# A change to a kernel

A Trainium2 kernel in raw Bass. Each change is traced through the code before it is run; then its result is given, and at the end why.

## The inputs

From the reference program:

~~~python
kernel_name = 'mk_decoder_preln_d2_seqx_r8_8fcdd1'
~~~

The reference program's inputs, by name, type and shape:

~~~text
x: float32 [2, 256, 512]
ctx_4096: float32 [2, 512, 512]
L0_xattn_x1_scale: float32 [1]
L0_xattn_x1_zp: float32 [1]
L0_xattn_x2_scale: float32 [1]
L0_xattn_x2_zp: float32 [1]
L0_ffn_w_gate: float32 [1376, 512]
L0_ffn_w_up: float32 [1376, 512]
L0_ffn_w_down: float32 [512, 1376]
L1_attn_freqs_cos: float32 [1, 64]
L1_attn_freqs_sin: float32 [1, 64]
L1_attn_wq: float32 [4096, 512]
L1_attn_wk: float32 [1024, 512]
L1_attn_wv: float32 [1024, 512]
L1_attn_wo: float32 [512, 4096]
L1_attn_k_cache: float32 [128, 32, 8, 128]
L1_attn_v_cache: float32 [128, 32, 8, 128]
L1_attn_block_idx: int32 [16]
L1_xattn_Wq: float32 [1536, 512]
L1_xattn_Wk: float32 [384, 512]
L1_xattn_Wv: float32 [384, 512]
L1_xattn_Wo: float32 [512, 1536]
L1_ffn_gate_w: float32 [512, 8]
L1_ffn_expert_w: float32 [8, 512, 512]
~~~

## The kernel

This version passes the check below. Parts that the changes do not touch are left out, as marked.

~~~python
from contextlib import ExitStack
import numpy as np
import concourse.bass as bass
from concourse import mybir
F32, BF16, U32, I32 = mybir.dt.float32, mybir.dt.bfloat16, mybir.dt.uint32, mybir.dt.int32
F8, FR = mybir.dt.float8e4, mybir.dt.float32r
ALU, ACT, AX = mybir.AluOpType, mybir.ActivationFunctionType, mybir.AxisListType
P = 128
B, S, D = 2, 256, 512
TOK = B * S
RT = TOK // P
KT = D // P
CTX = 512
TOPK = int(np.log(D))
LAGS = TOPK - 1
HALF = D // 2 + 1
MX = 32
INTER = 1376
IT = -(-INTER // P)
IP = IT * P
ROUND = 1.5 * 2.0 ** 23
EXPONENT = 0x7F800000
# ... lines 23 to 37 left out
def decoder_kernel(nc, x, ctx, ctx_t, qscale, wgu, wd, dft, idft, nyq, freqs, wq1, wk1, wv1, wo1,
                   kcache, vcache, block_idx, wq2, wk2, wv2, wo2, gate_w, expert_w, out):
    es = ExitStack()
    with es:
        def sb(name, shape, dt=F32):
            return es.enter_context(nc.sbuf_tensor(name, shape, dt))
# ... lines 44 to 46 left out
        h_base = nc.sbuf_base
        H = sb("H", [P, RT, D])
        ht_base = nc.sbuf_base
        HT = sb("HT", [P, KT, TOK])
        base2 = nc.sbuf_base
        arena2 = sb("arena2", [P, B * KEYS * KV2 + B * KK * KV2 * HD2])
        identf = sb("identf", [P, P])
# ... lines 54 to 59 stand in the diff
        var_eps = sb("var_eps", [P, RT])
        rstd = sb("rstd", [P, RT])
        qs = sb("qs", [P, 4])
        inv_s = sb("inv_s", [P, 2])
        s12 = sb("s12", [P, 1])
        dz = sb("dz", [P, 2])
        dzs = sb("dzs", [P, 2])
# ... lines 67 to 73 left out
        top_at = sb("top_at", [P, RT, 8], U32)
# ... lines 75 to 77 left out
        tapoff = sb("tapoff", [P, RT, LAGS], U32)
        blkamax = sb("blkamax", [P, IP // MX])
        blkinv = sb("blkinv", [P, IP // MX])
        blkscale = sb("blkscale", [P, IP // MX])
# ... lines 82 to 96 left out
        arena = sb("arena", [P, ARENA // 4])
        def parts_at(name, address, n, rows=P):
            return nc.alloc_sbuf_tensor_at(name, [rows, n], FR, offset=address)[:, :].bitcast(F32)
        def at(offset, n, dt=F32):
            size = 2 if dt == BF16 else 1 if dt == F8 else 4
            v = arena[:, offset // 4:offset // 4 + -(-n * size // 4)]
            return v if dt == F32 else v.bitcast(dt)
# ... lines 104 to 121 left out
        G = [at(offset, LAGS * D).rearrange("p (i f) -> p i f", i=LAGS) for offset in (23808, 38144, 0, 11520)]
# ... lines 123 to 134 left out
        WV2 = at(73728, KT * KV2 * HD2).rearrange("p (k c) -> p k c", k=KT)
        WN2 = HT[:].rearrange("p k t -> p (k t)")[:, 0:IP]
        idle = EV0[:, 0, CTX // P:KK, :].rearrange("p k c -> p (k c)")
        blk2 = idle[:, 0:4 * (IP // MX)].rearrange("p (i b) -> p i b", i=4)
        parts = idle[:, 4 * (IP // MX):4 * (IP // MX) + RT * D // 8].rearrange("p (r b) -> p r b", r=RT)
        blkinvs = (blkinv[:], blk2[:, 0], blk2[:, 1])
        blkscales = (blkscale[:], blk2[:, 2], blk2[:, 3])
# ... lines 142 to 147 stand in the diff
        EWK = at(94208, KT * KV2 * HD2).rearrange("p (k c) -> p k c", k=KT)
        EWV = at(100352, KT * KV2 * HD2).rearrange("p (k c) -> p k c", k=KT)
        CN = at(34048, 1024).rearrange("p (k f) -> p k f", k=2)
        HQT = at(34048, 2048, BF16).rearrange("p (k t) -> p k t", k=KT)
        CSD = at(38144, 1024).rearrange("p (b f) -> p b f", b=B)
        SG = at(38144, IP)
        I8 = at(43776, IP, F8)
        IQ = at(45184, IP, BF16)
        HQ = at(94208, 2048, BF16).rearrange("p (r f) -> p r f", r=RT)
        IQT = at(98304, IP, BF16).rearrange("p (k t) -> p k t", k=IT)
        H8 = at(101120, D, F8)
        WGU = at(106688, KT * 2 * IP, BF16).rearrange("p (k c) -> p k c", k=KT)
        WD = at(106688 + KT * 2 * IP * 2, IT * D, BF16).rearrange("p (k o) -> p k o", k=IT)
# ... lines 161 to 181 left out
        def bank(n):
            return PS[:, n, :]
        def bankb(n):
            return PS[:, n, :].bitcast(BF16)
        SC = [PS[:, 0:2, :].rearrange("p a n -> p (a n)"), PS[:, 2:4, :].rearrange("p a n -> p (a n)")]
        B_PT, B_OT, B_MISC = (4, 5), 6, 7
        Y_BANKS = (7, 6, 7, 6)
# ... lines 189 to 195 stand in the diff
            consts ident rowbase_done iota_done pool_chain dve_chain
# ... lines 197 to 203 stand in the diff
            sc_ready nmax_ready exp_done rsum_ready pn_ready pt_psum pt_out1 pt_out0 ot_psum ot_ev
            y_psum y_added
            lg_psum lg_diff lg_exp me_psum me_added""".split()
        s = {n: sem(n) for n in names}
        wq_in = [sem(f"wq_in{j}") for j in range(GH)]
        tap_in = [sem(f"tap_in{r}") for r in range(RT)]
        h2 = nc.dram_tensor("h2", (TOK, 2 * D), F32, kind="Internal").ap()
        ek_dram = nc.dram_tensor("ek_dram", (HD2, KV2 * B, CTX), F32, kind="Internal").ap()
        ev_dram = nc.dram_tensor("ev_dram", (P, B, CTX // P * KV2 * HD2), F32, kind="Internal").ap()
        v_dram = nc.dram_tensor("v_dram", (KEYS, KV1 * HD1), F32, kind="Internal").ap()
# ... lines 214 to 223 stand in the diff
            return 2 * GH * G - GH + j + 1
        def o_weights(g, last):
            return 2 * GH * g + (2 if last else 3) * GH
        WQ_SPLIT = {0: 0, 3: 1, 6: 2, 9: 3}
        WO_SPLIT = {10: 0, 11: 1, 12: 2, 13: 3}
        def tap_diagonal(r, k):
# ... lines 230 to 234 left out
        def blocks(ap, n):
            return ap.rearrange("p (b e) -> p b e", e=MX)
        def spread(ap, nb):
            return ap[:, 0:nb].unsqueeze(2).broadcast_to([P, nb, MX])
        block = es.enter_context(nc.Block())
        @block.sync
        def _(sp):
            sp.dma_start(X[:], x.rearrange("(r p) f -> p r f", p=P)).then_inc(s["x_in"], 16)
# ... lines 243 to 251 stand in the diff
                    src = wgu[c * 2 * P:(c + 1) * 2 * P, :].rearrange("(t p) f -> p t f", p=P)
                    dst = dst.rearrange("p (t f) -> p t f", t=2)
                else:
                    src = wd[(c - NCH) * P:(c - NCH + 1) * P, :]
                sp.dma_start(dst, src).then_inc(s[f"wx_in{c % 2}"], 16)
            load_chunk(0)
            load_chunk(1)
            sp.dma_start(CN, ctx[0, 0:2 * P, :].rearrange("(k p) f -> p k f", p=P)).then_inc(s["ctxn_in"], 16)
# ... lines 260 to 267 left out
            sp.wait_ge(s["h_ready"], RT)
            for c in range(2):
                sp.dma_start(h2[:, c * D:(c + 1) * D].rearrange("(r p) f -> p r f", p=P), H[:])\
                  .then_inc(s["h2_out"], 16)
            for n in range(1, 4):
                load_chunk(n + 1)
# ... lines 274 to 283 stand in the diff
            sp.dma_start(ev_dram, EV0[:, :, 0:CTX // P, :].rearrange("p b k c -> p b (k c)")).then_inc(s["spilled"], 16)
            sp.wait_ge(s["bidx_in"], 16)
            sp.wait_ge(s["tap_psum"], RT)
            def blocks_in(copy):
                for q in range(P // BLK):
                    with sp.Fori(0, NSEL * BLK // P) as t:
# ... lines 290 to 298 left out
            sp.wait_ge(s["wt_psum"], NCH + 2 * (D // P))
            sp.wait_ge(s["ectx_psum"], 16)
# ... lines 301 to 368 left out
                sp.wait_ge(s["me_added"], RT * (NEXP - 1) + r + 1)
                sp.dma_start(out[r * P:(r + 1) * P, :], X[:, r, :]).then_inc(s["out_done"], 16)
            sp.wait_ge(s["out_done"], 16 * RT)
        @block.gpsimd
        def _(pool):
            pool.memset(identf[:], 0.0).then_inc(s["pool_chain"], 1)
# ... lines 375 to 380 stand in the diff
                                   pattern=[[-1, P]], channel_multiplier=1).then_inc(s["ident"], 1)
# ... lines 382 to 388 stand in the diff
                        pool.wait_ge(s["ln_centred"], RT * stage + 2 * r - 3)
                        pool.tensor_tensor(H[:, r, :], H[:, r, :], H[:, r, :], ALU.mult).then_inc(s["ln_squared_p"], 1)
# ... lines 391 to 430 stand in the diff
                pool.tensor_tensor(fr(lo), raw, hi, ALU.subtract).then_inc(s["w_ready"], 1)
            layer_norm(1)
            layer_norm(2)
            for b in range(0, NSEL, 4):
                pool.wait_ge(s["kch_ready"], b // 4 + 1)
                pool.tensor_tensor(fr(KCL[:, b:b + 4]), KC[:, b:b + 4], KCH[:, b:b + 4], ALU.subtract)\
# ... lines 437 to 440 left out
            def attention(first, groups, hd):
                def group(g, gg, first_group=False, last=False):
                    for u in range(UNITS):
                        pool.wait_ge(s["rsum_ready"], UNITS * gg + u + 1)
                        pool.tensor_tensor(PR[:, u % 4, :], PR[:, u % 4, :],
                                           rsum[:, u % 4:u % 4 + 1].broadcast_to([P, KEYS]),
                                           ALU.mult).then_inc(s["pn_ready"], 1)
                        if first == 0 and u == (6 if first_group else 4):
                            pool.wait_ge(s["v_hi"], gg + 1)
                            pool.tensor_tensor(fr(VSL), VS1, VSH, ALU.subtract).then_inc(s["v_ready"], 1)
# ... lines 451 to 457 left out
                        if u - 2 in WQ_SPLIT and not last:
# ... lines 459 to 461 left out
                        if u - 2 in WO_SPLIT:
                            j = WO_SPLIT[u - 2]
                            weight_lo(o_weights(gg, last) - GH + j + 1, WOL[0:hd, j], WO[0:hd, j], WOH[0:hd, j])
# ... lines 465 to 467 left out
                group(groups - 1, first + groups - 1, last=True)
# ... lines 469 to 477 left out
        def _(act):
# ... lines 479 to 490 left out
            def context_step(n):
                act.wait_ge(s["ectx_psum"], n + 1)
                b, m = divmod(n, 8)
                if m < 4:
                    o, i = EK0[:, m, b, 0:CTX], bank(6 + n % 2)[0:HD2, :]
                else:
                    o, i = EV0[:, b, m - 4, :], bank(6 + n % 2)[:, 0:KV2 * HD2]
                act.activation(o, i, ACT.Copy).then_inc(s["ectx_ev"], 1)
            def weight_step(w):
                act.wait_ge(s["wt_psum"], w + 1)
                if w < NCH:
                    act.activation(WGU[:, :, w * 2 * P:(w + 1) * 2 * P],
                                   bankb(4 + w % 2).rearrange("p (k c) -> p k c", k=KT), ACT.Copy)\
                       .then_inc(s["wt_ev"], 1)
                else:
                    d, part = divmod(w - NCH, 2)
                    k0, k1 = (0, 8) if part == 0 else (8, IT)
                    act.activation(WD[:, k0:k1, d * P:(d + 1) * P],
                                   bankb(4 + w % 2)[:, 0:(k1 - k0) * P].rearrange("p (k c) -> p k c", c=P),
                                   ACT.Copy).then_inc(s["wt_ev"], 1)
            def tap_diagonals(r):
                if r == 0:
                    act.wait_ge(s["tapw_ready"], 1)
                    act.wait_ge(s["ident"], 1)
                    act.wait_ge(s["cn_used"], 4)
                if r >= 2:
                    act.wait_ge(s["tap_psum"], r - 1)
# ... lines 518 to 536 stand in the diff
                               ACT.Copy).then_inc(s[ready], 1)
            for r in range(RT):
                quantised_out(r, r, "at_psum", "at_ready")
            quantised_out(0, 6, "hqt_psum", "hqt_ready")
            def gate_tanh(r):
                act.wait_ge(s["gu_psum"], r + 1)
                if r:
                    act.wait_ge(s["sg_free"], r)
                act.activation(SG, PS[:, 0:3, :].rearrange("p a n -> p (a n)")[:, 0:IP], ACT.Tanh, scale=0.5)\
                   .then_inc(s["tanh_ready"], 1)
            def inner_transposed(r):
                for part, (k0, k1) in enumerate(((0, 8), (8, IT))):
# ... lines 549 to 565 left out
            def rope_cos(n, table):
                act.wait_ge(s["q_psum"], n + 1)
                act.wait_ge(s["q_raw"], n)
                act.activation(QTMP, bank(B_MISC), ACT.Copy, scale=table[:, 0:1]).then_inc(s["q_cos"], 1)
            def attention(first, groups, rotated, hd, new_values_out):
                def queries_out(G, j):
# ... lines 572 to 574 left out
                    else:
                        act.wait_ge(s["q_psum"], n + 1)
                        act.activation(QT[0:hd, j, :], bank(B_MISC)[0:hd, :], ACT.Copy,
                                       scale=float(hd) ** -0.5).then_inc(s["q_raw"], 1)
# ... lines 579 to 581 left out
                def exps(U, slot, pair):
                    act.wait_ge(s["nmax_ready"], U + 1)
                    act.activation(PR[:, slot, :], SC[pair][:, 0:KEYS], ACT.Exp, bias=nmax[:, slot:slot + 1],
                                   accum_out=psum_exp[:, slot:slot + 1]).then_inc(s["exp_done"], 1)
                def group(g, tail, last):
                    for u in range(UNITS):
# ... lines 588 to 609 left out
                        if u in Q_OUT and not last:
# ... lines 611 to 613 left out
                        if not (last and u >= UNITS - 2):
# ... lines 615 to 618 left out
                        if u in WQ_SPLIT and not last:
# ... lines 620 to 636 left out
            for n in range(KPAIRS + GH):
# ... lines 638 to 640 left out
                act.activation(QTMP, bank(4 + n % 4), ACT.Copy,
                               scale=(rope_k if n < KPAIRS else rope_q)[:, 0:1]).then_inc(s["q_cos"], 1)
# ... lines 643 to 661 left out
            for j in range(GH):
                act.wait_ge(s["q_psum"], KPAIRS + NH1 + j + 1)
                act.activation(QT[0:HD2, j, :], bank(4 + j)[0:HD2, :], ACT.Copy, scale=float(HD2) ** -0.5)\
# ... lines 665 to 683 left out
        def _(dve):
            chain = [0]
            def step(ins):
                chain[0] += 1
                ins.then_inc(s["dve_chain"], 1)
                dve.wait_ge(s["dve_chain"], chain[0])
            def layer_norm(stage):
                if stage < 3:
                    def summed(out):
                        step(dve.tensor_reduce(parts2[:], parts.rearrange("p r (b e) -> p r b e", e=8),
                                               AX.X, ALU.add))
                        step(dve.tensor_reduce(out, parts2[:], AX.X, ALU.add))
                    for r in range(RT):
                        ins = dve.tensor_reduce(parts[:, r, :], X[:, r, :].rearrange("p (b e) -> p b e", e=8),
                                                AX.X, ALU.add)
                    step(ins)
                    summed(mean_var[:, :, 0])
                    step(dve.tensor_scalar(mean_var[:, :, 0], mean_var[:, :, 0], 1.0 / D, None, ALU.mult))
                    for r in (2, 0, 3, 1):
                        dve.tensor_scalar(H[:, r, :], X[:, r, :], mean_var[:, r, 0:1], None, ALU.subtract)\
                           .then_inc(s["ln_centred"], 1)
                    for r in range(2):
                        dve.wait_ge(s["ln_centred"], RT * stage + 2 * (r + 1))
                        dve.tensor_tensor(H[:, r, :], H[:, r, :], H[:, r, :], ALU.mult).then_inc(s["ln_squared_d"], 1)
                    for r in range(RT):
# ... lines 709 to 712 left out
                        ins = dve.tensor_reduce(parts[:, r, :], H[:, r, :].rearrange("p (b e) -> p b e", e=8),
                                                AX.X, ALU.add)
                    step(ins)
                    summed(var_eps[:])
                    dve.tensor_scalar(var_eps[:], var_eps[:], 1.0 / D, 1e-5, ALU.mult, ALU.add)\
                       .then_inc(s["ln_var"], 1)
                else:
# ... lines 720 to 723 left out
                    dve.tensor_scalar(var_eps[:], mean_var[:, :, 1], 1e-5, None, ALU.add).then_inc(s["ln_var"], 1)
                dve.wait_ge(s["ln_rstd"], stage + 1)
                for r in range(RT):
                    dve.tensor_scalar(H[:, r, :], X[:, r, :], mean_var[:, r, 0:1], rstd[:, r:r + 1],
                                      ALU.subtract, ALU.mult).then_inc(s["h_ready"], 1)
            def transposed(i):
                for k in (1, 3):
                    dve.wait_ge(s["ht_psum"], KT * i + k + 1)
                    dve.tensor_copy(HT[:, k, :], bank(k)).then_inc(s["ht_dve"], 1)
                if i:
                    for k in range(KT):
# ... lines 735 to 785 stand in the diff
                block_scale(src, n, 16.0)
                step(dve.tensor_tensor(blocks(src, n), blocks(src, n), spread(blkinv, nb), ALU.mult))
                step(dve.tensor_scalar(q8, src, 7.5 / 64, -7.5 / 64, ALU.min, ALU.max, saturate=False))
                return dve.tensor_tensor(blocks(dst, n), blocks(q8, n), spread(blkscale, nb), ALU.mult)
            dve.wait_ge(s["x_in"], 16)
            layer_norm(0)
            dve.wait_ge(s["qs_in"], 16)
            dve.reciprocal(inv_s[:], qs[:].rearrange("p (i c) -> p c i", c=2)[:, 0, :]).then_inc(s["qs_ready"], 1)
            step(dve.tensor_tensor(s12[:], qs[:, 0:1], qs[:, 2:3], ALU.mult))
            step(dve.tensor_scalar(dz[:], qs[:].rearrange("p (i c) -> p c i", c=2)[:, 1, :], -1.0, 128.0,
                                   ALU.mult, ALU.add))
            step(dve.tensor_scalar(dzs[:], dz[:], s12[:, 0:1], None, ALU.mult))
            step(dve.tensor_scalar(dconst[:], dzs[:, 0:1], dz[:, 1:2], float(D), ALU.mult, ALU.mult))
            transposed(0)
            dve.wait_ge(s["freqs_in"], 16)
            dve.tensor_copy(rope_k[:, 0:1], cs[:, 0:1])
            dve.tensor_copy(rope_k[0:64, 1:2], cs[0:64, 1:2])
            step(dve.tensor_scalar(rope_k[64:128, 1:2], cs[64:128, 1:2], -1.0, None, ALU.mult))
# ... lines 804 to 815 stand in the diff
                dve.tensor_copy(c[:, 1:HALF], bank(r)[:, 1:HALF])
                dve.tensor_copy(c[:, HALF:D], bank(r)[:, HALF - 2:0:-1])
                dve.tensor_copy(tapv[:, r, LAGS:TOPK], bank(r)[:, 0:1])
                step(dve.memset(c[:, 0:1], -3.0e38))
                step(dve.max(top8[:, r, :], c))
                step(dve.max_index(top_at[:, r, :], top8[:, r, :], c))
                step(dve.tensor_copy(tapv[:, r, 0:LAGS], top8[:, r, 0:LAGS]))
            dve.wait_ge(s["rowbase_done"], 1)
            step(dve.tensor_scalar(rowbase[:], rowbase[:], 2.0 * D, None, ALU.mult))
            dve.tensor_tensor(tapoff[:], top_at[:, :, 0:LAGS],
                              rowbase[:].unsqueeze(2).broadcast_to([P, RT, LAGS]), ALU.add)\
               .then_inc(s["off_ready"], 1)
# ... lines 828 to 846 stand in the diff
            dve.wait_ge(s["tap_added"], RT)
            layer_norm(1)
            for b in range(B):
                dve.wait_ge(s["csum_psum"], b + 1)
                dve.tensor_scalar(CSD[:, b, :], bank(4 + b), dzs[:, 0:1], None, ALU.mult).then_inc(s["csum_used"], 1)
            dve.wait_ge(s["h_ready"], 2 * RT)
            for r in range(RT):
                h = H[:, r, :]
                step(dve.tensor_scalar(h, h, inv_s[:, 0:1], qs[:, 1:2], ALU.mult, ALU.add))
                step(dve.tensor_scalar(h, h, 0.0, 255.0, ALU.max, ALU.min))
                dve.tensor_scalar(HQ[:, r, :], h, ROUND, -(ROUND + 128.0), ALU.add, ALU.add)\
                   .then_inc(s["q1_ready"], 1)
            for r in range(RT):
                dve.wait_ge(s["q1_ready"], r + 1)
                ins = dve.tensor_reduce(rowsum[:, r:r + 1], HQ[:, r, :], AX.X, ALU.add)
            step(ins)
            step(dve.tensor_scalar(rowsum[:], rowsum[:], dzs[:, 1:2], dconst[:, 0:1], ALU.mult, ALU.add))
            for r in range(RT):
                dve.wait_ge(s["b_psum"], r + 1)
                step(dve.scalar_tensor_tensor(H[:, r, :], bank(4 + r), s12[:, 0:1], CSD[:, r // 2, :],
                                              ALU.mult, ALU.add))
                dve.scalar_tensor_tensor(X[:, r, :], H[:, r, :], rowsum[:, r:r + 1], X[:, r, :],
                                         ALU.add, ALU.add).then_inc(s["b_used"], 1)
# ... lines 870 to 875 left out
            def down_added(r):
                dve.wait_ge(s["down_psum"], r + 1)
                dve.tensor_tensor(X[:, r, :], X[:, r, :], bank(7), ALU.add).then_inc(s["down_used"], 1)
                dve.wait_ge(s["down_used"], r + 1)
                dve.bn_stats(stats[:, r, :], X[:, r, :]).then_inc(s["ln_stats"], 1)
            for r in range(RT):
                dve.wait_ge(s["tanh_ready"], r + 1)
                step(dve.scalar_tensor_tensor(SG, SG, 1.0, PS[:, 0:3, :].rearrange("p a n -> p (a n)")[:, 0:IP],
                                              ALU.add, ALU.mult))
                dve.scalar_tensor_tensor(SG, SG, 0.5, PS[:, 3:6, :].rearrange("p a n -> p (a n)")[:, 0:IP],
                                         ALU.mult, ALU.mult).then_inc(s["up_used"], 1)
# ... lines 887 to 889 left out
                act_quant(IQ, SG, IP, I8).then_inc(s["iq_ready"], 1)
                dve.sem_inc(s["sg_free"], 1)
# ... lines 892 to 895 left out
            def rotate(n, bk, dst, table):
                dve.wait_ge(s["q_cos"], n + 1)
                dve.scalar_tensor_tensor(dst[0:64, :], bank(bk)[64:128, :], table[64:128, 1:2], QTMP[0:64, :],
                                         ALU.mult, ALU.add)
                dve.scalar_tensor_tensor(dst[64:128, :], bank(bk)[0:64, :], table[0:64, 1:2], QTMP[64:128, :],
                                         ALU.mult, ALU.add).then_inc(s["q_raw"], 1)
            def split_rows(n, lo, raw, hi):
# ... lines 903 to 905 left out
                dve.tensor_tensor(fr(lo), raw, hi, ALU.subtract).then_inc(s["q_ready"], 1)
            def attention(first, groups, rotated, hd, last_queries):
# ... lines 908 to 911 left out
                def row_sum(U, slot):
                    dve.wait_ge(s["exp_done"], U + 1)
                    dve.reciprocal(rsum[:, slot:slot + 1], psum_exp[:, slot:slot + 1]).then_inc(s["rsum_ready"], 1)
# ... lines 915 to 920 left out
                def head_out(G, j):
                    dve.wait_ge(s["ot_hi"], GH * G + j + 1)
                    dve.tensor_tensor(fr(OTL[0:hd, j, :]), bank(B_OT)[0:hd, :], OTH[0:hd, j, :], ALU.subtract)\
                       .then_inc(s["ot_ev"], 1)
                def output_added(G, r, bk):
                    dve.wait_ge(s["y_psum"], RT * G + r + 1)
                    dve.tensor_tensor(X[:, r, :], X[:, r, :], bank(bk), ALU.add).then_inc(s["y_added"], 1)
                    if r == RT - 1:
                        dve.wait_ge(s["y_added"], RT * (G + 1))
                def group(g, tail, last):
                    for u in range(UNITS):
# ... lines 932 to 934 left out
                        scored = not (last and u >= UNITS - 2)
# ... lines 936 to 938 left out
                        if not first:
                            for half in range(2):
                                ks = slice(3 * half, 3 * half + 3)
                                dve.wait_ge(s["pt_hi"], 2 * U + half + 1)
                                dve.tensor_tensor(fr(PTL[:, (u // 4) % 2, ks, cols]),
                                                  bank(B_PT[half])[:, 0:3 * P].rearrange("p (k c) -> p k c", k=3),
                                                  PTH[:, (u // 4) % 2, ks, cols], ALU.subtract)\
# ... lines 946 to 953 left out
                        head = (g, GH - 1) if tail and u == 0 else (g + 1, Q_OUT[u]) if u in Q_OUT and not last else None
# ... lines 955 to 962 left out
                        if u in Q_SPLIT and not last:
# ... lines 964 to 994 left out
            for h in range(KV2):
                dve.wait_ge(s["kch_ready"], 4 + h + 1)
                dve.tensor_tensor(fr(EKL[:, h, :, 0:CTX]), EK[:, h, :, 0:CTX], EKH[:, h, :, 0:CTX], ALU.subtract)\
                   .then_inc(s["kcl_ready"], 1)
            for h in range(KV2):
# ... lines 1000 to 1002 left out
                dve.tensor_tensor(fr(lo), raw, hi, ALU.subtract).then_inc(s["kcl_ready"], 1)
# ... lines 1004 to 1010 left out
            def expert_lo(n, e):
                dve.wait_ge(s["exw_hi"], n + 1)
                dve.tensor_tensor(fr(EXWL[:, e]), EXW[:, e], EXWH[:, e], ALU.subtract).then_inc(s["exw_ready"], 1)
# ... lines 1014 to 1024 left out
            dve.tensor_tensor(gate_e[:], top8[:, :, 1], top8[:, :, 0], ALU.subtract).then_inc(s["lg_diff"], 1)
            dve.wait_ge(s["lg_exp"], 1)
            step(dve.tensor_scalar(gate_p[:, 0, :], gate_e[:], 1.0, None, ALU.add))
            step(dve.reciprocal(gate_p[:, 0, :], gate_p[:, 0, :]))
            step(dve.tensor_tensor(gate_p[:, 1, :], gate_e[:], gate_p[:, 0, :], ALU.mult))
            for r in range(RT):
                dve.tensor_scalar(wexp[:, r, :], iota8[:], gate_at[:, r, 0:1], gate_p[:, 0, r:r + 1],
                                  ALU.is_equal, ALU.mult)
                ins = dve.tensor_scalar(wexp2[:, r, :], iota8[:], gate_at[:, r, 1:2], gate_p[:, 1, r:r + 1],
                                        ALU.is_equal, ALU.mult)
            step(ins)
            step(dve.tensor_tensor(wexp[:], wexp[:], wexp2[:], ALU.add))
            def two_experts(i, last):
                for e in range(2):
                    for r in range(RT):
                        dve.wait_ge(s["me_psum"], RT * (2 * i + e) + r + 1)
                        dve.scalar_tensor_tensor(X[:, r, :], bank(4 * e + r), wexp[:, r, bass.ds(2 * i + e, 1)],
                                                 X[:, r, :], ALU.mult, ALU.add).then_inc(s["me_added"], 1)
                    dve.wait_ge(s["me_added"], RT * (2 * i + e + 1))
                    if not last:
# ... lines 1045 to 1050 left out
        def _(pe):
# ... lines 1052 to 1061 left out
            def context_step(n):
                b, m = divmod(n, 8)
                pe.wait_ge(s["ctxt_in"], 16 * (b + 1))
                if n >= 2:
                    pe.wait_ge(s["ectx_ev"], n - 1)
                for k in range(KT):
                    if m < 4:
                        mm = pe.matmul(bank(6 + n % 2)[0:HD2, :], EWK[:, k, m * HD2:(m + 1) * HD2], CTXT[:, k, :],
                                       start=k == 0, stop=k == KT - 1)
                    else:
                        mm = pe.matmul(bank(6 + n % 2)[:, 0:KV2 * HD2], CTXT[:, k, (m - 4) * P:(m - 3) * P],
                                       EWV[:, k, :], start=k == 0, stop=k == KT - 1)
                mm.then_inc(s["ectx_psum"], 1)
            steps = [0]
            def weight_step(c):
                pe.wait_ge(s["wq8_ready"], c + 1)
                parts = [(0, 8)] if c < NCH else [(0, 8), (8, IT)]
                for k0, k1 in parts:
                    w = steps[0]
                    if w >= 2:
                        pe.wait_ge(s["wt_ev"], w - 1)
                    bb = bankb(4 + w % 2)
                    for n in range(k0, k1):
                        col = (n % KT) * 2 + n // KT if c < NCH else n - k0
                        mm = pe.transpose(bb[:, col * P:(col + 1) * P], WQ8[:, c % 2, n * P:(n + 1) * P], identb[:])
                    mm.then_inc(s["wt_psum"], 1)
                    steps[0] += 1
# ... lines 1089 to 1096 left out
            weight_step(0)
            pe.wait_ge(s["ew_in"], 32)
            for n in CONTEXT_AT[0]:
                context_step(n)
            weight_step(1)
            pe.wait_ge(s["power_ready"], 2)
            for r in range(RT):
                o, rows = bank(r)[:, 0:HALF], slice(r * P, (r + 1) * P)
# ... lines 1105 to 1112 stand in the diff
                for k in range(TOPK):
                    src = H[:, r, :] if k == LAGS else G[r][:, k, :]
                    mm = pe.matmul(bank(r), tap_diagonal(r, k), src, start=k == 0, stop=k == LAGS)
                mm.then_inc(s["tap_psum"], 1)
            for c in range(2, len(CHUNKS)):
                weight_step(c)
                if c in TAPS_AT:
                    taps(TAPS_AT[c])
                for n in CONTEXT_AT.get(c, ()):
                    context_step(n)
            pe.wait_ge(s["cn_used"], 4)
            pe.wait_ge(s["wt_ev"], steps[0])
            for b in range(B):
                for k in range(KT):
                    mm = pe.matmul(bank(4 + b), onesb[:], CQ[:, b, k, :], start=k == 0, stop=k == KT - 1)
# ... lines 1128 to 1133 left out
            pe.wait_ge(s["ectx_ev"], 16)
            for r in range(RT):
# ... lines 1136 to 1138 left out
                for k in range(KT):
                    mm = pe.matmul(bank(4 + r), HQT[:, k, r * P:(r + 1) * P], CQ[:, r // 2, k, :],
# ... lines 1141 to 1148 left out
            WIDTHS = [(0, 512), (512, 1024), (1024, IP)]
            def gate_up(r):
# ... lines 1151 to 1154 left out
                for half in range(2):
                    for w, (c0, c1) in enumerate(WIDTHS):
                        for k in range(KT):
                            mm = pe.matmul(bank(3 * half + w)[:, 0:c1 - c0], HQT[:, k, r * P:(r + 1) * P],
                                           WGU[:, k, half * IP + c0:half * IP + c1], start=k == 0, stop=k == KT - 1)
                mm.then_inc(s["gu_psum"], 1)
            def down(r):
                pe.wait_ge(s["iq_ready"], r + 1)
                for part, (k0, k1) in enumerate(((0, 8), (8, IT))):
# ... lines 1164 to 1178 left out
            for r in range(RT):
# ... lines 1180 to 1183 left out
                down(r)
# ... lines 1185 to 1195 left out
            def attention(first, groups, hd, keys, new_values):
                def scores(g, U, u, pair):
                    j, r = divmod(u, RT)
                    rows = slice(r * P, (r + 1) * P)
                    for part, (c0, c1) in enumerate(((0, 512), (512, KEYS))):
# ... lines 1201 to 1223 left out
                def project_out(g, r, bk, heads=range(GH), last=False):
                    if r == 0:
                        pe.wait_ge(s["w_ready"], o_weights(g, last))
# ... lines 1227 to 1233 left out
                def group(g, tail, last):
                    for u in range(UNITS):
# ... lines 1236 to 1244 left out
                        if not (last and u >= UNITS - 2):
# ... lines 1246 to 1260 left out
                        if tail and 1 <= u <= RT:
                            if u == 1:
                                pe.wait_ge(s["q_raw"], KPAIRS + GH * (g + 1))
                            elif u >= 3:
                                pe.wait_ge(s["y_added"], RT * (g - 1) + u - 2)
                            project_out(g - 1, u - 1, Y_BANKS[u - 1])
                        if u in Q_UNITS and not last:
# ... lines 1268 to 1290 left out
                for r in range(RT):
                    project_out(g, r, LAST_BANKS[r], range(GH - 1), last=True)
                head_values(g, GH - 1)
                for r in range(RT):
                    project_out(g, r, LAST_BANKS[r], range(GH - 1, GH), last=True)
# ... lines 1296 to 1383 left out
def kernel(**inputs):
# ... lines 1385 to 1402 left out
    data = {
# ... lines 1404 to 1407 left out
        "wgu": _np.concatenate([padded(a["L0_ffn_w_gate"], IP, D), padded(a["L0_ffn_w_up"], IP, D)]),
        "wd": padded(a["L0_ffn_w_down"], D, IP),
# ... lines 1410 to 1435 left out
~~~

## The check

Each version is built for the chip and then run in the instruction-level simulator with its race detector on. The run must end, and the outputs must be finite and agree with the reference within bounds. A version can fail by a data race, a semaphore race, a deadlock, NaN or inf, wrong values, a read of memory that it has not written, or a refusal by the build. The simulator fills memory that was never written with NaN and refuses most reads of bytes that still belong to an earlier tile.

## Change 1, to the kernel above

~~~diff
--- before.py
+++ after.py
@@ -54,6 +54,8 @@
         identb = sb("identb", [P, P], BF16)
         onesb = sb("onesb", [P, P], BF16)
         minus_half = sb("minus_half", [P, RT])
+        neg_magic = sb("neg_magic", [P, 1])
+        qconst = sb("qconst", [P, 4])
         stats = sb("stats", [P, RT, 6])
         mean_var = sb("mean_var", [P, RT, 2])
         parts2 = sb("parts2", [P, RT, D // 64])
@@ -142,6 +144,8 @@
         WX = at(49152, 2 * IP).rearrange("p (i n) -> p i n", i=2)
         WN = at(60416, IP)
         WM = at(66048, IP)
+        WN1 = at(129216, IP)
+        MAGIC_AT = ((129216 + 4 * IP, 129216 + 6 * IP), (77312, 77312 + 2 * IP))
         WQ8 = at(71680, 2 * IP, BF16).rearrange("p (i n) -> p i n", i=2)
         CTXT = at(77312, 2048).rearrange("p (k t) -> p k t", k=KT)
         CQ = at(86016, 4096, BF16).rearrange("p (b k f) -> p b k f", b=B, k=KT)
@@ -189,7 +193,7 @@
         V_BANKS = (6, 7, 6, 7)
         LAST_BANKS = (7, 0, 1, 2)
         names = """x_in qs_in dft_in freqs_in gw_in bidx_in ctxn_in ctxt_in ew_in wx_in0 wx_in1 kc_in vc_in
-            scales_ready wn_ready wq_rounded
+            wq_rounded
             vn_out0 vn_out1 vr_in v_hi v_ready pt_hi
             ek_in ev_in spilled kch_ready kcl_ready w_hi w_ready ht_hi ht_lo q_raw q_hi ot_hi exw_hi exw_ready
             wkv_in wo_in exw_in0 exw_in1 h2_out out_done
@@ -197,7 +201,7 @@
             ln_stats ln_centred ln_squared_d ln_squared_p ln_var ln_rstd h_ready ht_psum ht_act ht_dve
             dft_psum sq_ready power_ready corr_psum tap_diff tap_exp off_ready tapw_ready dg_ready tap_psum tap_added
             qs_ready cn_used csum_psum csum_used q1_ready at_psum at_ready b_psum b_used
-            wx_used wq8_ready wt_psum wt_ev ectx_psum ectx_ev
+            wx_used wexp_ready magic_ready wq8_ready wt_psum wt_ev ectx_psum ectx_ev
             hq_ready hqt_psum hqt_ready gu_psum tanh_ready up_used sg_free iq_ready iqt_psum iqt_ready
             down_psum down_used
             q_psum q_cos q_ready vn_psum vn_ev vs_ready
@@ -214,10 +218,14 @@
         h2_flat = h2.rearrange("a (b o) -> (a b) o", o=1)
         NCH = IT
         CHUNKS = [2 * D] * NCH + [IP] * (D // P)
-        SHARED = 6
-        CONTEXT_AT = {0: (0, 1), 1: (2, 3), 2: (4, 5), 3: (6, 7), 5: (8, 9), 6: (10, 11), 7: (12, 13), 8: (14, 15)}
-        TAPS_AT = {5: 0, 6: 1, 8: 2, 9: 3}
+        CONTEXT_AT = {0: (0, 1), 2: (2, 3), 3: (4, 5), 4: (6, 7), 5: (8, 9), 6: (10, 11), 7: (12, 13), 8: (14, 15)}
+        TAPS_AT = {9: 0, 10: 1, 12: 2, 13: 3}
         KPAIRS = KV1 // 2
+        def weight_normal(c):
+            n = CHUNKS[c]
+            return (WN if c % 2 == 0 else WN1 if c < NCH else WN2)[:, 0:n]
+        def weight_magic(c):
+            return at(MAGIC_AT[int(c >= NCH)][c % 2], CHUNKS[c], BF16)
         def q_weights(G, j):
             if isinstance(G, int) and G in (0, KV1):
                 return 2 * GH * G + j + 1
@@ -243,9 +251,7 @@
             sp.dma_start(qs[:], qscale.partition_broadcast(P)).then_inc(s["qs_in"], 16)
             sp.dma_start(dft_sb, dft).then_inc(s["dft_in"], 16)
             def load_chunk(c):
-                if c >= 2 + SHARED:
-                    sp.wait_ge(s["wn_ready"], c - 1 - SHARED)
-                elif c >= 2:
+                if c >= 2:
                     sp.wait_ge(s["wx_used"], c - 1)
                 dst = WX[:, c % 2, 0:CHUNKS[c]]
                 if c < NCH:
@@ -274,10 +280,11 @@
                 sp.wait_ge(s["cn_used"], n)
                 sp.dma_start(CN, ctx[n // 2, (n % 2) * 2 * P:(n % 2 + 1) * 2 * P, :]
                              .rearrange("(k p) f -> p k f", p=P)).then_inc(s["ctxn_in"], 16)
-            load_chunk(5)
+            for c in range(5, 8):
+                load_chunk(c)
             sp.wait_ge(s["ectx_psum"], 8)
             sp.dma_start(CTXT, ctx_t[1].rearrange("(k p) t -> p k t", p=P)).then_inc(s["ctxt_in"], 16)
-            for c in range(6, len(CHUNKS)):
+            for c in range(8, len(CHUNKS)):
                 load_chunk(c)
             sp.wait_ge(s["ectx_ev"], 16)
             sp.dma_start(ek_dram, EK0[:, :, :, 0:CTX].rearrange("p h b t -> p (h b) t")).then_inc(s["spilled"], 16)
@@ -375,6 +382,9 @@
             pool.memset(identb[:], 0.0).then_inc(s["pool_chain"], 1)
             pool.memset(onesb[:], 1.0).then_inc(s["consts"], 1)
             pool.memset(minus_half[:], -0.5).then_inc(s["consts"], 1)
+            pool.memset(neg_magic[:], -ROUND / 2).then_inc(s["consts"], 1)
+            for i, v in enumerate((0.0, 255.0, ROUND, -(ROUND + 128.0))):
+                pool.memset(qconst[:, i:i + 1], v).then_inc(s["consts"], 1)
             pool.wait_ge(s["pool_chain"], 2)
             for m in (identf, identb):
                 pool.affine_select(out=m[:], in_=m[:], compare_op=ALU.not_equal, fill=1.0, base=0,
@@ -382,7 +392,7 @@
             pool.iota(rowbase[:], pattern=[[P, RT]], base=0, channel_multiplier=1)\
                 .then_inc(s["rowbase_done"], 1)
             pool.iota(iota8i[:], pattern=[[1, NEXP]], base=0, channel_multiplier=0).then_inc(s["iota_done"], 1)
-            pool.wait_ge(s["consts"], 2)
+            pool.wait_ge(s["consts"], 7)
             def layer_norm(stage):
                 if stage < 3:
                     for r in range(2, RT):
@@ -391,40 +401,39 @@
                 pool.wait_ge(s["ln_var"], stage + 1)
                 pool.tensor_tensor(rstd[:], var_eps[:], minus_half[:], ALU.pow).then_inc(s["ln_rstd"], 1)
             layer_norm(0)
-            pool.wait_ge(s["qs_ready"], 1)
-            for n in range(4):
+            def context_quantised(n):
                 pool.wait_ge(s["ctxn_in"], 16 * (n + 1))
                 pool.tensor_scalar(CN, CN, inv_s[:, 1:2], qs[:, 3:4], ALU.mult, ALU.add)\
                     .then_inc(s["pool_chain"], 1)
                 pool.wait_ge(s["pool_chain"], 2 + 2 * n + 1)
-                pool.tensor_scalar(CN, CN, 0.0, 255.0, ALU.max, ALU.min).then_inc(s["pool_chain"], 1)
+                pool.tensor_scalar(CN, CN, qconst[:, 0:1], qconst[:, 1:2], ALU.max, ALU.min)\
+                    .then_inc(s["pool_chain"], 1)
                 pool.wait_ge(s["pool_chain"], 2 + 2 * n + 2)
-                pool.tensor_scalar(CQ[:, n // 2, (n % 2) * 2:(n % 2) * 2 + 2, :], CN, ROUND, -(ROUND + 128.0),
+                pool.tensor_scalar(CQ[:, n // 2, (n % 2) * 2:(n % 2) * 2 + 2, :], CN, qconst[:, 2:3], qconst[:, 3:4],
                                    ALU.add, ALU.add).then_inc(s["cn_used"], 1)
-            pool.wait_ge(s["h2_out"], 32)
-            pool.wait_ge(s["off_ready"], 1)
-            def gather(r, k):
+            def gather(n):
+                r, k = divmod(n, LAGS)
                 pool.indirect_dma_start(G[r][:, k, :], None, h2_flat,
                                         bass.IndirectOffsetOnAxis(ap=tapoff[:, r, k:k + 1], axis=0))\
                     .then_inc(tap_in[r], 16)
-            def normalised(c):
-                n, nb = CHUNKS[c], CHUNKS[c] // MX
-                pool.wait_ge(s["scales_ready"], c - SHARED + 1)
-                pool.tensor_tensor(blocks((WN, WN2)[c % 2][:, 0:n], n), blocks(WX[:, c % 2, 0:n], n),
-                                   spread(blkinvs[c % 3], nb), ALU.mult).then_inc(s["wn_ready"], 1)
             def scaled(c):
                 n, nb = CHUNKS[c], CHUNKS[c] // MX
                 q = WQ8[:, c % 2, 0:n]
-                pool.wait_ge(s["wq_rounded"], c - SHARED + 1)
+                pool.wait_ge(s["wq_rounded"], c + 1)
                 pool.tensor_tensor(blocks(q, n), blocks(q, n), spread(blkscales[c % 3], nb), ALU.mult)\
                     .then_inc(s["wq8_ready"], 1)
-            for r in range(RT):
-                for k in range(LAGS):
-                    gather(r, k)
-            normalised(SHARED)
-            for c in range(SHARED, len(CHUNKS)):
-                if c + 1 < len(CHUNKS):
-                    normalised(c + 1)
+            pool.wait_ge(s["qs_ready"], 1)
+            context_quantised(0)
+            context_quantised(1)
+            for c in range(3):
+                scaled(c)
+                if c < 2:
+                    context_quantised(c + 2)
+            pool.wait_ge(s["h2_out"], 32)
+            pool.wait_ge(s["off_ready"], 1)
+            for c in range(3, len(CHUNKS)):
+                for n in range(4 * (c - 3), min(4 * (c - 2), RT * LAGS)):
+                    gather(n)
                 scaled(c)
             def weight_lo(n, lo, raw, hi):
                 pool.wait_ge(s["w_hi"], n)
@@ -518,19 +527,32 @@
                 for k in range(TOPK):
                     act.activation(tap_diagonal(r, k), identf[:], ACT.Copy, scale=tapw[:, r, k:k + 1])\
                        .then_inc(s["dg_ready"], 1)
+            def magic(c):
+                act.wait_ge(s["wexp_ready"], c + 1)
+                if c >= 2:
+                    act.wait_ge(s["wq_rounded"], c - 1)
+                act.activation(weight_magic(c), WM[:, 0:CHUNKS[c]], ACT.Relu, bias=neg_magic[:, 0:1],
+                               scale=ROUND / 2).then_inc(s["magic_ready"], 1)
             transposed(0)
+            act.wait_ge(s["consts"], 3)
+            magic(0)
+            magic(1)
             for m in range(KT):
                 act.wait_ge(s["dft_psum"], m + 1)
                 act.activation(SQ[:, m, :], bank(m), ACT.Square).then_inc(s["sq_ready"], 1)
-            for w in range(NCH + 2 * (D // P)):
-                if w == 3:
+            for c in range(len(CHUNKS)):
+                if c + 2 < len(CHUNKS) and c != 2:
+                    magic(c + 2)
+                if c in TAPS_AT:
+                    tap_diagonals(TAPS_AT[c])
+                for w in [c] if c < NCH else [2 * c - NCH, 2 * c - NCH + 1]:
+                    weight_step(w)
+                for n in CONTEXT_AT.get(c, ()):
+                    context_step(n)
+                if c == 2:
                     act.wait_ge(s["tap_diff"], 1)
                     act.activation(tapw[:], tapv[:], ACT.Exp).then_inc(s["tap_exp"], 1)
-                weight_step(w)
-                if w in TAPS_AT:
-                    tap_diagonals(TAPS_AT[w])
-                for n in CONTEXT_AT.get(w, ()):
-                    context_step(n)
+                    magic(c + 2)
             def quantised_out(r, bk, psum, ready):
                 act.wait_ge(s[psum], r + 1)
                 act.activation(HQT[:, :, r * P:(r + 1) * P], bankb(bk)[:, 0:D].rearrange("p (k c) -> p k c", k=KT),
@@ -735,51 +757,35 @@
                         dve.wait_ge(s["ht_hi"], KT * (i - 1) + k + 1)
                         dve.tensor_tensor(fr(HTL[:, k, :]), HT[:, k, :], HTH[:, k, :], ALU.subtract)\
                            .then_inc(s["ht_lo"], 1)
-            def block_scale(src, n, down, blkinv=blkinv, blkscale=blkscale, last=None):
+            def block_scale(src, n, down, blkinv=blkinv, blkscale=blkscale):
                 nb = n // MX
                 step(dve.tensor_reduce(blkamax[:, 0:nb], blocks(src, n), AX.X, ALU.max, apply_absolute_value=True))
                 a = blkamax[:, 0:nb].bitcast(U32)
                 step(dve.tensor_scalar(a, a, EXPONENT, None, ALU.bitwise_and))
                 step(dve.tensor_scalar(blkscale[:, 0:nb], blkamax[:, 0:nb], TINY, down, ALU.max, ALU.mult))
-                if last:
-                    dve.reciprocal(blkinv[:, 0:nb], blkscale[:, 0:nb]).then_inc(last, 1)
-                    return
                 step(dve.reciprocal(blkinv[:, 0:nb], blkscale[:, 0:nb]))
-            def weight_chunk(c):
+            def weight_normalised(c):
                 n = CHUNKS[c]
-                nb = n // MX
-                w, nn, mm, q = WX[:, c % 2, 0:n], WN[:, 0:n], WM[:, 0:n], WQ8[:, c % 2, 0:n]
+                w, nn = WX[:, c % 2, 0:n], weight_normal(c)
                 dve.wait_ge(s[f"wx_in{c % 2}"], 16 * (c // 2 + 1))
-                block_scale(w, n, 0.25)
-                chain[0] += 1
-                dve.tensor_tensor(blocks(nn, n), blocks(w, n), spread(blkinv, nb), ALU.mult)\
-                   .then_inc(s["dve_chain"], 1)
-                dve.wait_ge(s["dve_chain"], chain[0])
-                step(dve.tensor_scalar(mm.bitcast(U32), nn.bitcast(U32), EXPONENT, None, ALU.bitwise_and))
-                dve.sem_inc(s["wx_used"], 1)
-                step(dve.tensor_scalar(mm, mm, 1.0, ROUND / 2, ALU.max, ALU.mult))
-                step(dve.tensor_tensor(nn, nn, mm, ALU.add))
+                if c >= 3:
+                    dve.wait_ge(s["wq8_ready"], c - 2)
+                block_scale(w, n, 0.25, blkinvs[c % 3], blkscales[c % 3])
+                dve.tensor_tensor(blocks(nn, n), blocks(w, n), spread(blkinvs[c % 3], n // MX), ALU.mult)\
+                   .then_inc(s["wx_used"], 1)
+                dve.wait_ge(s["wx_used"], c + 1)
+                if c:
+                    dve.wait_ge(s["magic_ready"], c)
+                dve.tensor_scalar(WM[:, 0:n].bitcast(U32), nn.bitcast(U32), EXPONENT, None, ALU.bitwise_and)\
+                   .then_inc(s["wexp_ready"], 1)
+            def weight_rounded(c):
+                n = CHUNKS[c]
+                nn, mm, q = weight_normal(c), weight_magic(c), WQ8[:, c % 2, 0:n]
+                dve.wait_ge(s["magic_ready"], c + 1)
+                step(dve.scalar_tensor_tensor(nn, mm, ROUND / 2, nn, ALU.add, ALU.subtract))
                 if c >= 2:
                     dve.wait_ge(s["wt_psum"], c - 1 if c - 2 < NCH else NCH + 2 * (c - 2 - NCH) + 2)
-                step(dve.tensor_tensor(q, nn, mm, ALU.subtract))
-                step(dve.tensor_scalar(q, q, 6.0, -6.0, ALU.min, ALU.max))
-                dve.tensor_tensor(blocks(q, n), blocks(q, n), spread(blkscale, nb), ALU.mult)\
-                   .then_inc(s["wq8_ready"], 1)
-            def chunk_scales(c):
-                dve.wait_ge(s[f"wx_in{c % 2}"], 16 * (c // 2 + 1))
-                if c >= SHARED + 3:
-                    dve.wait_ge(s["wq8_ready"], c - 2)
-                block_scale(WX[:, c % 2, 0:CHUNKS[c]], CHUNKS[c], 0.25, blkinvs[c % 3], blkscales[c % 3],
-                            s["scales_ready"])
-            def chunk_rounded(c):
-                n = CHUNKS[c]
-                nn, mm, q = (WN, WN2)[c % 2][:, 0:n], WM[:, 0:n], WQ8[:, c % 2, 0:n]
-                dve.wait_ge(s["wn_ready"], c - SHARED + 1)
-                step(dve.tensor_scalar(mm.bitcast(U32), nn.bitcast(U32), EXPONENT, None, ALU.bitwise_and))
-                step(dve.tensor_scalar(mm, mm, 1.0, ROUND / 2, ALU.max, ALU.mult))
-                step(dve.tensor_tensor(nn, nn, mm, ALU.add))
-                dve.wait_ge(s["wt_psum"], c - 1 if c - 2 < NCH else NCH + 2 * (c - 2 - NCH) + 2)
-                step(dve.tensor_tensor(q, nn, mm, ALU.subtract))
+                step(dve.scalar_tensor_tensor(q, mm, ROUND / 2, nn, ALU.add, ALU.subtract))
                 dve.tensor_scalar(q, q, 6.0, -6.0, ALU.min, ALU.max).then_inc(s["wq_rounded"], 1)
             def act_quant(dst, src, n, q8):
                 nb = n // MX
@@ -804,12 +810,16 @@
             step(dve.tensor_scalar(rope_q[:], rope_k[:], float(HD1) ** -0.5, None, ALU.mult))
             dve.wait_ge(s["iota_done"], 1)
             step(dve.tensor_copy(iota8[:], iota8i[:]))
-            weight_chunk(0)
-            weight_chunk(1)
+            weight_normalised(0)
+            weight_normalised(1)
+            weight_rounded(0)
+            weight_normalised(2)
+            weight_rounded(1)
             dve.wait_ge(s["sq_ready"], KT)
             for i in range(2):
                 dve.tensor_tensor(SQ[:, i, :], SQ[:, i, :], SQ[:, i + 2, :], ALU.add).then_inc(s["power_ready"], 1)
-            weight_chunk(2)
+            weight_normalised(3)
+            weight_rounded(2)
             for r in range(RT):
                 dve.wait_ge(s["corr_psum"], r + 1)
                 c = CR[:, r % 2, :]
@@ -828,19 +838,17 @@
             step(dve.tensor_reduce(tapm[:], tapv[:], AX.X, ALU.max))
             dve.tensor_tensor(tapv[:], tapv[:], tapm[:].unsqueeze(2).broadcast_to([P, RT, TOPK]), ALU.subtract)\
                .then_inc(s["tap_diff"], 1)
-            weight_chunk(3)
+            weight_normalised(4)
+            weight_rounded(3)
             dve.wait_ge(s["tap_exp"], 1)
             step(dve.tensor_reduce(tapm[:], tapw[:], AX.X, ALU.add))
             step(dve.reciprocal(tapm[:], tapm[:]))
             dve.tensor_tensor(tapw[:], tapw[:], tapm[:].unsqueeze(2).broadcast_to([P, RT, TOPK]), ALU.mult)\
                .then_inc(s["tapw_ready"], 1)
-            for c in range(4, SHARED):
-                weight_chunk(c)
-            chunk_scales(SHARED)
-            for c in range(SHARED, len(CHUNKS)):
+            for c in range(4, len(CHUNKS)):
                 if c + 1 < len(CHUNKS):
-                    chunk_scales(c + 1)
-                chunk_rounded(c)
+                    weight_normalised(c + 1)
+                weight_rounded(c)
             for r in range(RT):
                 dve.wait_ge(s["tap_psum"], r + 1)
                 dve.tensor_tensor(X[:, r, :], X[:, r, :], bank(r), ALU.add).then_inc(s["tap_added"], 1)
@@ -1105,8 +1113,6 @@
                 pe.matmul(o, SQ[:, 0, rows], idft_sb[:, 0, :], start=True, stop=False)
                 pe.matmul(o, SQ[:, 1, rows], idft_sb[:, 1, :], start=False, stop=False)
                 pe.matmul(o, SQ[0:1, 2, rows], nyq_sb[0:1, :], start=False, stop=True).then_inc(s["corr_psum"], 1)
-            for n in CONTEXT_AT[1]:
-                context_step(n)
             def taps(r):
                 pe.wait_ge(s["dg_ready"], TOPK * (r + 1))
                 pe.wait_ge(tap_in[r], 16 * LAGS)
~~~

### Trace

1. Hunks in order.
 - Allocations: `neg_magic` (4 B) and `qconst` (16 B).
 - Views: `WN1` at 129216 and the four `MAGIC_AT` slots.
 - Semaphores: `scales_ready` and `wn_ready` leave; `wexp_ready` and `magic_ready` arrive.
 - Tables: `SHARED` goes; `CONTEXT_AT` and `TAPS_AT` are renumbered; `weight_normal` and `weight_magic` arrive.
 - SP: `load_chunk` waits only on `wx_used`; chunks 5 to 7 load before `ectx_psum` 8.
 - Pool: five more memsets, `consts` 7, pointer scalars, interleaved quantising, gathers and `scaled`.
 - ACT: `magic(c)` and a loop over chunks.
 - DVE: `weight_normalised` and `weight_rounded` replace three functions; their call sites move.
 - PE: `CONTEXT_AT[1]` is no longer run.

2. Bytes. IP = 11*128 = 1408; there are 15 chunks, 0..10 of 1024 elements and 11..14 of 1408. WGU is 106688 + 4*2816*2 = 129216; WD is 129216..140480. WN1 covers 129216..134848. Early magic slots start at 134848 and 137664 and need 2048 B; the second ends at 139712. Late slots start at 77312 and 80128 with 2816 B each, ending at 82944 inside CTXT (77312..85504). All fit, but they alias WD and CTXT.

3. Does a WD write hit a live WN1 or magic slot? The first is `weight_step(11)`, which waits `wt_psum` 12. PE gives that after `wq8_ready` 12, Pool after `wq_rounded` 12. DVE reaches that count only after rounding chunks 9 and 10, the last users of WN1 and the early slots. That chain of waits orders the overwrite.

4. Does late magic hit a live CTXT? Chunk 11 is the first to use 77312. ACT issues `magic(11)` at c = 9, having passed `context_step(15)` at c = 8, which waits `ectx_psum` 16. All PE reads of CTXT are then complete. A later reuse by SP is mostly unprinted; the printed `sp.wait_ge(s["wt_psum"], NCH + 2 * (D // P))`, 19, lies behind every magic read. What `blocks_in` targets before that wait is left out. Early owners of 129216..139712 and the gathers' destination neighbours among the left-out views cannot be checked either.

5. WX reuse: `load_chunk(c)` waits `wx_used` c-1, incremented by the tensor_tensor of chunk c-2; the reduction before it was a `step`. For c = 2 the count is 1, for c = 14 it is 13. The buffer is free each time.

6. WM has one copy. `weight_normalised(c)` waits `magic_ready` c before overwriting, so `magic(c-1)` has finished reading. `magic(c)` waits `wexp_ready` c+1. The magic slot is reused two chunks later: `act.wait_ge(s["wq_rounded"], c - 1)` covers chunk c-2, and its last reader was waited by `step` before the increment. No gap here.

7. WN, WN1, WN2 and WQ8. Chunk c+2 writes the same normal buffer after `weight_rounded(c)`, whose reading instructions are steps. WN2 (HT) serves 11 and 13; DVE has passed `sq_ready`, behind the DFT's `dft_psum`. WQ8 waits: c = 2 needs `wt_psum` 1, c = 12 needs 11, c = 13 needs 13, c = 14 needs 15; each matches the PE count for chunk c-2. The final clip is not a step, but only Pool follows it, through `wq_rounded`.

8. Could scale slot c%3 be overwritten while Pool uses it? `weight_normalised(c)` for c >= 3 waits `wq8_ready` c-2, meaning chunks 0..c-3 are scaled. Chunk 3 needs 1, chunk 14 needs 12. `blk2` is the first 176 floats of `idle`, and context evacuation writes only slots 0..CTX/P-1 of EV0.

9. Deadlock, first trips. ACT holds SQ until `magic(0)` and `magic(1)`. DVE normalises 0, then 1 (`magic_ready` 1), rounds 0, normalises 2 (`magic_ready` 2), rounds 1, and only then waits `sq_ready`. Chunk 2's load needs `wx_used` 1. No cycle so far. Pool: quantise 0, 1, scale 0, quantise 2, scale 1, quantise 3, scale 2. CN loads 1..3 follow chunk loads 2..4, needing `wx_used` 1, 2, 3, the last from chunk 2, which does not await Pool. PE gets `wq8_ready` 1 and 2, then `power_ready`, and correlates. DVE's chunk 3 needs `magic_ready` 3, which ACT gives at c = 0 before `weight_step(0)`; rounding 2 needs `wt_psum` 1.

10. Deadlock around the softmax. At c = 2 ACT postpones `magic(4)` past `tap_diff` and Exp. DVE issues `tap_diff`, then normalises 4 (`magic_ready` 4, from c = 1), rounds 3, then waits `tap_exp`. PE's chunk 2 and contexts 2, 3 need `wq8_ready` 3, whose rounding precedes the correlation reads. `magic(4)` needs `wexp_ready` 5 and `wq_rounded` 3, both reached before DVE's wait. Pool waits `off_ready`, set before chunk 4, so nothing circles.

11. Middle and end. ACT at c needs normal chunk c+2, following rounding of c, which needs PE chunk c-2, already behind ACT. At c = 12, `magic(14)` needs rounding 12, hence `wt_psum` 11 only. Diagonals 2 at c = 12 wait `tap_psum` 1, from PE at c = 9. ACT indices: c = 11 gives 11, 12; c = 14 gives 17, 18; 19 in total. Contexts 0..15 appear in the same order on both engines, and key 1 is absent, matching the removed PE lines. SP waits `ectx_psum` 8 after load 7; contexts 6, 7 follow chunk 4, needing only loads through 5. Gathers cover 0..19 by c = 7.

12. Arithmetic. With K = ROUND/2, Relu(K*e - K) is 0, K, 3K for e = 1, 2, 4 and 0 for smaller e. These have few significant bits, so BF16 holds them exactly. Adding K restores M = K*max(e,1). Then M - n is rounded on M's grid, and M minus that gives the rounded n; M is an even multiple of its ulp, so ties go the same way. The sign is right: M - (M - n) = n. The clip follows as before.

13. Operands. `neg_magic` and the slices of `qconst` are fp32 [P,1]; the constants 12582912, -12583040 and -6291456 are exact. `consts` rises 2+1+4 = 7; ACT needs 3. The Trainium skill's page on TensorE calls GPSIMD per-Q7 strict FIFO, and an instruction completes when all cores do, so 3 implies `neg_magic`. Relu is in every table set, by the skill's ScalarE page. The pointer scalars share a dtype. Each `scalar_tensor_tensor` has SBUF inputs from partition 0. The two new tensors hold 20 B a partition; the total cannot be formed.

14. Weighing: every new buffer has its reuse closed by a count, the wait graph advances, and rounding is exact. The riskiest access is `magic(11)` into CTXT, closed by `act.wait_ge(s["ectx_psum"], n + 1)` at n = 15. The residual risk is a left-out view in 129216..140480 alive early. The forecast is a pass.

Verdict before the run: it passes the check (chance of passing: 83 in 100).

### Result

The version passed the check. It also gave the right result on a Trainium2 chip.

## Why change 1 passed

A near version failed with a data race:

~~~text
RaceCondition: Single-core race (core 0)
READ(arena) without proper synchronization with prior op WRITE(arena) which is Activation instruction #48, but this READ is only synchronized with Activation instructions through #46.
Prior Instruction I-1349 : ACT Activation wait:S[wq_rounded]>=10 out=[dt.bfloat16@arena_set+40064:[[70656, 128], [1, 1408]]] in=[dt.float32@arena_set+16512:[[35328, 128], [1, 1408]], dt.float32@neg_magic_set:[[1, 128], [1, 1]], 6291456, 0] func=ActivationFunctionType.Relu  update:S[magic_ready]++1
[cut]
~~~

From that version to this one:

~~~diff
--- before.py
+++ after.py
@@ -219,6 +219,6 @@
         NCH = IT
         CHUNKS = [2 * D] * NCH + [IP] * (D // P)
-        CONTEXT_AT = {0: (0, 1), 2: (2, 3), 3: (4, 5), 4: (6, 7), 5: (8, 9), 6: (10, 11), 7: (12, 13), 9: (14, 15)}
-        TAPS_AT = {8: 0, 10: 1, 12: 2, 13: 3}
+        CONTEXT_AT = {0: (0, 1), 2: (2, 3), 3: (4, 5), 4: (6, 7), 5: (8, 9), 6: (10, 11), 7: (12, 13), 8: (14, 15)}
+        TAPS_AT = {9: 0, 10: 1, 12: 2, 13: 3}
         KPAIRS = KV1 // 2
         def weight_normal(c):
~~~

The easiest place to break is CTXT. `MAGIC_AT` puts the late magic slots at 77312 and 80128, inside CTXT (77312..85504), which the PE reads through context 15.

ACT issues `magic(11)` at c = 9, at the head of the iteration, into 80128..82944. It waits only for `wexp_ready` 12 and `wq_rounded` 10; neither concerns contexts. What protects CTXT is the printed table entry `8: (14, 15)`. At c = 8 ACT passes `act.wait_ge(s["ectx_psum"], n + 1)` with n = 15, so all CTXT reads are complete before the later `magic(11)`.

The near version had `9: (14, 15)`. There `magic(11)` precedes those context steps on ACT. The message shows exactly this write: `wait:S[wq_rounded]>=10`, element 40064 of bf16, byte 80128, 1408 elements, `magic_ready`. The reader is not named, but `#46` places it. In the near version the two ACT instructions before this write are weight step 8 (#47) and the last diagonal of tap set 0 (#46), which the PE awaits through `dg_ready` in `taps(0)` at c = 8. The PE's next wait on a later ACT instruction is `wt_ev` 9, in weight step 10. Of its reads in between, only those of contexts 14 and 15 are of CTXT. For context 14, the k = 1 operand at 80384..80896 lies inside the slot.

The deciding rule comes from the code and the message: an overwriter on another engine must first wait, directly or through a chain of waits, for the last read. `TAPS_AT` changed too; where `tap_diagonal` lies is not printed, but moving tap set 0 from c = 8 to c = 9 puts it behind `magic(11)` on ACT, so it adds no wait ahead of that write.

The trace in hindsight. The forecast was right. Step 4 decided it, and step 14 named the same access and closing wait. Step 4 is false where it says "Chunk 11 is the first to use 77312": chunk 11 is odd and takes 80128, as the message shows; 77312 first goes to chunk 12. Both slots lie in CTXT, so the conclusion stands. Steps 4 and 14 left open the unprinted views and what `blocks_in` targets; the simulator pass settles those for the race check, and the chip gave the right result. Step 13 left the space total open; the build accepted it.

To carry over. When a scratch slot is laid over a buffer another engine still reads, find the first iteration that writes the slot and check that the writer has already waited for the last read. If a schedule table places those reads, recheck this for each entry moved.
